# A change to a kernel

A Trainium2 kernel in Tile. Each change is traced through the code before it is run; then its result is given, and at the end why.

## The inputs

From the reference program:

~~~python
kernel_name = 'mk_cond_seq_d2_seqx_r2_c563f6'
~~~

The reference program's inputs, by name, type and shape:

~~~text
x: float32 [8, 512, 512]
cond_2048: float32 [8, 1024]
mask_BxSx1_fk1: float32 [8, 512, 1]
mask_BxS_ff1: float32 [8, 512]
L0_cond_ln_w: float32 [512]
L0_cond_ln_b: float32 [512]
L0_cond_Wq: float32 [512, 512]
L0_cond_bq: float32 [512]
L0_cond_Wk: float32 [512, 512]
L0_cond_bk: float32 [512]
L0_cond_Wv: float32 [512, 512]
L0_cond_bv: float32 [512]
L0_cond_W_emb: float32 [1024, 1024]
L0_cond_b_emb: float32 [1024]
L0_cond_ln2_w: float32 [512]
L0_cond_ln2_b: float32 [512]
L0_cond_W_out: float32 [512, 512]
L0_cond_b_out: float32 [512]
L1_cond_norm_w: float32 [512]
L1_cond_norm_b: float32 [512]
L1_cond_q_w: float32 [512, 512]
L1_cond_q_b: float32 [512]
L1_cond_k_w: float32 [512, 512]
L1_cond_k_b: float32 [512]
L1_cond_v_w: float32 [512, 512]
L1_cond_v_b: float32 [512]
L1_cond_emb_w: float32 [1024, 1024]
L1_cond_emb_b: float32 [1024]
L1_cond_sb_norm_w: float32 [512]
L1_cond_sb_norm_b: float32 [512]
L1_cond_out_w: float32 [512, 512]
L1_cond_out_b: float32 [512]
~~~

## The kernel

This version passes the check below.

~~~python
from contextlib import ExitStack
from itertools import chain, islice
import concourse.bass as bass
import concourse.tile as tile
from concourse import mybir
from concourse.masks import make_identity
from concourse._compat import with_exitstack
F32 = mybir.dt.float32
F32R = mybir.dt.float32r
AF = mybir.ActivationFunctionType
ALU = mybir.AluOpType
AX = mybir.AxisListType
B, S, D, TE = 8, 512, 512, 1024
P = 128
NC = S // P
ND = D // P
EPS = 1e-5
MASK = 1.0e6
MM = 216
TR = 107
COL = {}
_n = 0
for _l in ("L0", "L1"):
    for _k, _w in (("ln_w", 4), ("ln_b", 4), ("ln2_w", 4), ("ln2_b", 4), ("b_emb", 8)):
        COL[_l, _k] = _n
        _n += _w
for _l in ("L0", "L1"):
    COL[_l, "mask"] = _n
    _n += 32
@with_exitstack
def kernel_body(ctx: ExitStack, tc: tile.TileContext, x, cond, mask0, mask1, w0, w1, out):
    nc = tc.nc
    layers = {"L0": w0, "L1": w1}
    masks = {"L0": mask0, "L1": mask1}
    const = ctx.enter_context(tc.tile_pool(name="const", bufs=1))
    wp = ctx.enter_context(tc.tile_pool(name="wp", bufs=1))
    sb = ctx.enter_context(tc.tile_pool(name="sb", bufs=2))
    sm = ctx.enter_context(tc.tile_pool(name="sm", bufs=2))
    ps = ctx.enter_context(tc.tile_pool(name="ps", bufs=2, space=bass.MemoryType.PSUM))
    dr = ctx.enter_context(tc.tile_pool(name="dr", bufs=1, space=bass.MemoryType.DRAM))
    BUFS = {"xc": 4, "xT": 16, "v": 6, "A": 12, "hl": 2, "yT": 4, "y": 3, "aux": 1, "stk": 4}
    BANKS = {"mm": 2, "S": 2, "ST": 2, "a": 1, "d": 1}
    def big(tag, name, dtype=F32, shape=(P, 512)):
        return sb.tile(list(shape), dtype, name=name, tag=tag, bufs=BUFS[tag])
    def bank(tag, name, parts=P):
        return ps.tile([parts, 512], F32, name=name, tag=tag, bufs=BANKS[tag])
    def mm_bank(name):
        return bank("mm", name)
    def chunk(i):
        return slice(i * P, (i + 1) * P)
    full = slice(0, 512)
    ident = const.tile([P, P], F32, name="ident")
    make_identity(nc, ident)
    mhalf = const.tile([P, NC], F32, name="mhalf")
    nc.gpsimd.memset(mhalf, -0.5)
    rows = big("y", "rows", shape=(P, P))
    nc.vector.memset(rows, 0.0)
    for l in ("L0", "L1"):
        for k, n in (("ln_w", 4), ("ln_b", 4), ("ln2_w", 4), ("ln2_b", 4), ("b_emb", 8)):
            r = COL[l, k]
            nc.scalar.dma_start(rows[r : r + n, :], layers[l][k].rearrange("(r c) -> r c", c=P))
        r = COL[l, "mask"]
        nc.scalar.dma_start(rows[r : r + 32, :], masks[l].rearrange("b (c p) -> (b c) p", p=P))
    cps = mm_bank("cps")
    nc.tensor.transpose(cps[:, :P], rows, ident)
    cols = const.tile([P, P], F32, name="cols")
    nc.vector.tensor_copy(cols, cps[:, :P])
    def col(l, k, i):
        c = COL[l, k] + i
        return cols[:, c : c + 1]
    sel = const.tile([P, 2, P], F32R, name="sel")
    nc.gpsimd.memset(sel.bitcast(F32), 0.0)
    nc.gpsimd.memset(sel[0:2, 0].bitcast(F32), 1.0)
    nc.gpsimd.memset(sel[64:66, 1].bitcast(F32), 1.0)
    selq, selv = sel[:, 0, :], sel[:, 1, :]
    sel8 = const.tile([P, 8], F32, name="sel8")
    nc.vector.tensor_reduce(
        sel8, ident.rearrange("p (c b) -> p b c", c=4)[:, 0:8, :], AX.X, ALU.add
    )
    eg = const.tile([P, 4, 32], F32, name="eg")
    nc.gpsimd.memset(eg, 0.0)
    for g in range(4):
        nc.gpsimd.memset(eg[:, g, g : g + 1], 1.0)
    mbd = {}
    for l in ("L0", "L1"):
        mrow = big("y", f"mrow{l}", shape=(B, 512))
        nc.scalar.dma_start(mrow, masks[l])
        nc.vector.tensor_scalar(mrow, mrow, -1.0, MASK, ALU.add, ALU.mult)
        mhl = big("hl", f"mhl{l}", F32R, (B, 2, 512))
        nc.vector.tensor_copy(mhl[:, 0, :], mrow)
        nc.vector.tensor_tensor(mhl[:, 1, :], mrow, mhl[:, 0, :].bitcast(F32), ALU.subtract)
        mbd[l] = dr.tile([B, 2, 512], F32, name=f"mbd{l}")
        nc.scalar.dma_start(mbd[l], mhl.bitcast(F32))
    W = {"L0": {}, "L1": {}}
    def load_w(l, k):
        raw = big("stk", f"raw{l}{k}", shape=(P, ND, 512))
        nc.sync.dma_start(raw, layers[l][k].rearrange("(j p) e -> p j e", p=P))
        W[l]["raw" + k] = raw
    def split_w(l, k):
        raw = W[l]["raw" + k]
        W[l][k] = ([], [])
        for j in range(ND):
            hi = wp.tile([P, 512], F32R, name=f"{l}{k}h{j}", tag=f"{k}h{j}")
            lo = wp.tile([P, 512], F32R, name=f"{l}{k}l{j}", tag=f"{k}l{j}")
            if k == "Wo":
                nc.scalar.copy(hi, raw[:, j, :])
                nc.vector.tensor_tensor(lo, raw[:, j, :], hi.bitcast(F32), ALU.subtract)
            else:
                sc = col(l, "ln_w", j)
                nc.scalar.activation(hi, raw[:, j, :], AF.Copy, scale=sc)
                nc.vector.scalar_tensor_tensor(
                    lo, raw[:, j, :], sc, hi.bitcast(F32), ALU.mult, ALU.subtract
                )
            W[l][k][0].append(hi)
            W[l][k][1].append(lo)
    def prep_bias(l):
        w = layers[l]
        lnb32 = big("y", f"lnb32{l}", shape=(P, ND, 32))
        nc.gpsimd.memset(lnb32, 0.0)
        for j in range(ND):
            nc.gpsimd.tensor_copy(lnb32[:, j, 0:1], col(l, "ln_b", j))
        bf = big("y", f"bf{l}", shape=(96, 512))
        nc.gpsimd.memset(bf, 0.0)
        for i, k in enumerate(("bq", "bk", "bv")):
            nc.gpsimd.dma_start(bf[32 * i : 32 * i + 1, :], w[k].unsqueeze(0))
        bps = bank("a", f"bps{l}", 96)
        for i, k in ((1, "Wk"), (2, "Wv"), (0, "Wq")):
            for j in range(ND):
                nc.tensor.matmul(
                    bps[32 * i : 32 * i + 32, :],
                    lnb32[:, j, :],
                    W[l]["raw" + k][:, j, :],
                    start=(j == 0),
                    stop=(j == ND - 1),
                )
        nc.vector.tensor_tensor(bf, bps, bf, ALU.add)
        if l == "L1":
            bt = bank("S", "bt")
            for g in range(4):
                nc.tensor.transpose(bt[:, 96 * g : 96 * g + 96], bf[:, chunk(g)], ident[:96, :96])
            bc = const.tile([P, 4, 2], F32, name="bcol")
            nc.vector.tensor_copy(
                bc, bt[:, 0:384].rearrange("p (g c e) -> p g c e", g=4, c=3)[:, :, 0:2, 0]
            )
            W[l]["bcol"] = bc
        W[l]["bf"] = bf
    def prep_bias_rows(l):
        bf = W[l].pop("bf")
        bhl = const.tile([P, 512], F32R, name=f"bhl{l}", tag="bhl")
        nc.gpsimd.memset(bhl.bitcast(F32), 0.0)
        nc.vector.tensor_copy(bhl[0:96], bf)
        nc.gpsimd.memset(bhl[96:98].bitcast(F32), 1.0)
        blo = big("y", f"blo{l}", F32R, (96, 512))
        nc.vector.tensor_tensor(blo, bf, bhl[0:96].bitcast(F32), ALU.subtract)
        for i in range(3):
            nc.gpsimd.dma_start(
                bhl[32 * i + 1 : 32 * i + 2].bitcast(F32), blo[32 * i : 32 * i + 1].bitcast(F32)
            )
        W[l]["bhl"] = bhl
    def load_bo(l):
        bo = const.tile([P, 512], F32, name=f"bo{l}", tag="bo")
        nc.sync.dma_start(bo, layers[l]["bo"].partition_broadcast(P))
        W[l]["bo"] = bo
    silT = const.tile([P, 8, 32], F32, name="silT")
    def prep_cond():
        cs = big("hl", "cs", shape=(B, TE))
        nc.scalar.dma_start(cs, cond)
        nc.scalar.activation(cs, cs, AF.Silu)
        cp = mm_bank("cp")
        for kb in range(8):
            nc.tensor.transpose(cp[:, 8 * kb : 8 * kb + 8], cs[:, chunk(kb)], ident[:8, :8])
        nc.gpsimd.memset(silT, 0.0)
        nc.vector.tensor_copy(silT[:, :, 0:8], cp[:, 0:64].rearrange("p (k b) -> p k b", k=8))
    def prep_emb(l):
        ssb = []
        for h in range(2):
            ep = mm_bank(f"ep{l}{h}")
            for t in range(2):
                raw = big("stk", f"we{l}{h}{t}", shape=(P, 4, 512))
                nc.sync.dma_start(
                    raw,
                    layers[l]["W_emb"][512 * t : 512 * t + 512, 512 * h : 512 * h + 512].rearrange(
                        "(k p) e -> p k e", p=P
                    ),
                )
                for cg in range(4):
                    nc.tensor.matmul(
                        ep[32 * cg : 32 * cg + 32, :], silT[:, 4 * t + cg, :], raw[:, cg, :],
                        start=(t == 0), stop=(t == 1),
                    )
            ev = big("y", f"ev{l}{h}")
            nc.vector.tensor_copy(ev, ep)
            sp = mm_bank(f"sp{l}{h}")
            for j in range(ND):
                nc.tensor.matmul(sp[:, 8 * j : 8 * j + 8], ev[:, chunk(j)], sel8, start=True, stop=True)
            t = const.tile([P, ND, 8], F32, name=f"emb{l}{h}")
            for j in range(ND):
                nc.vector.tensor_scalar(
                    t[:, j, :], sp[:, 8 * j : 8 * j + 8], col(l, "b_emb", 4 * h + j), None, ALU.add
                )
            ssb.append(t)
        sc = const.tile([P, ND, 8], F32, name=f"sc{l}")
        sh = const.tile([P, ND, 8], F32, name=f"sh{l}")
        nc.vector.tensor_scalar(ssb[0], ssb[0], 1.0, None, ALU.add)
        for j in range(ND):
            nc.vector.tensor_scalar(sc[:, j, :], ssb[0][:, j, :], col(l, "ln2_w", j), None, ALU.mult)
            nc.vector.scalar_tensor_tensor(
                sh[:, j, :], ssb[0][:, j, :], col(l, "ln2_b", j), ssb[1][:, j, :], ALU.mult, ALU.add
            )
        W[l]["sc"], W[l]["sh"] = sc, sh
    def normalize(srcs, tag):
        s = tag[0]
        mv = sm.tile([P, NC, 2], F32, name=f"mv{tag}", tag="mv" + s)
        for c in range(NC):
            st = sm.tile([P, 6], F32, name=f"st{tag}{c}", tag="st" + s)
            nc.vector.bn_stats(st, srcs[c])
            nc.vector.bn_aggr(mv[:, c, :], st)
        ve = sm.tile([P, NC], F32, name=f"ve{tag}", tag="ve" + s)
        nc.gpsimd.tensor_scalar(ve, mv[:, :, 1], 1.0, EPS, ALU.mult, ALU.add)
        rstd = sm.tile([P, NC], F32, name=f"rs{tag}", tag="rs" + s)
        nc.gpsimd.tensor_tensor(rstd, ve, mhalf, ALU.pow)
        nm = sm.tile([P, NC], F32, name=f"nm{tag}", tag="nm" + s)
        nc.gpsimd.tensor_scalar(nm, mv[:, :, 0], -1.0, 0.0, ALU.mult, ALU.add)
        for c in range(NC):
            nc.gpsimd.tensor_scalar(
                srcs[c], srcs[c], nm[:, c : c + 1], rstd[:, c : c + 1], ALU.add, ALU.mult
            )
    st = {}
    def load_x(l, b, src):
        xs = []
        for c in range(NC):
            xt = big("xc", f"x{l}{b}{c}")
            nc.sync.dma_start(xt, src[chunk(c), :])
            xs.append(xt)
        normalize(xs, f"f{l}{b}")
        st[l, "xs", b] = xs
    def run(gen):
        for _ in gen:
            pass
    def mix(a, b, na, nb):
        a, b = iter(a), iter(b)
        live = [True, True]
        while any(live):
            for i, (g, n) in enumerate(((a, na), (b, nb))):
                for _ in range(n):
                    c = next(g, None)
                    if c is None:
                        live[i] = False
                        break
                    yield c
    def transpose_x(l, b, tag="mm"):
        xs = st.pop((l, "xs", b))
        hi, lo = [], []
        for j in range(ND):
            tp = bank(tag, f"xp{l}{b}{j}")
            for c in range(NC):
                nc.tensor.transpose(tp[:, chunk(c)], xs[c][:, chunk(j)], ident)
                yield TR
            h = big("xT", f"xh{l}{b}{j}", F32R)
            o = big("xT", f"xl{l}{b}{j}", F32R)
            nc.scalar.copy(h, tp)
            nc.vector.tensor_tensor(o, tp, h.bitcast(F32), ALU.subtract)
            hi.append(h)
            lo.append(o)
        st[l, "xT", b] = (hi, lo)
    def project(pt, left, right, lsl, rsl, extra=None):
        n = 3 * ND + (extra is not None)
        i = 0
        for a, r in ((0, 0), (0, 1), (1, 0)):
            for j in range(ND):
                nc.tensor.matmul(
                    pt, left[a][j][:, lsl], right[r][j][:, rsl], start=(i == 0), stop=(i == n - 1)
                )
                i += 1
                yield MM
        if extra is not None:
            nc.tensor.matmul(pt, extra[0], extra[1], start=False, stop=True)
            yield MM
    def values(l, b):
        vs = []
        for c in range(NC):
            vp = mm_bank(f"vp{l}{b}{c}")
            yield from project(vp, st[l, "xT", b], W[l]["Wv"], chunk(c), full, (selv, W[l]["bhl"]))
            t = big("v", f"v{l}{b}{c}")
            nc.scalar.activation(t, vp, AF.Copy, scale=col(l, "mask", 4 * b + c))
            vs.append(t)
        st[l, "v", b] = vs
    def hidden(l, b, tag="mm"):
        ys = st.pop((l, "ys", b))
        sc, sh = W[l]["sc"], W[l]["sh"]
        hh, hl = [], []
        for j in range(ND):
            tp = bank(tag, f"hp{l}{b}{j}")
            for c in range(NC):
                nc.tensor.transpose(tp[:, chunk(c)], ys[c][:, chunk(j)], ident)
                yield TR
            h = big("xT", f"hh{l}{b}{j}", F32R)
            o = big("xT", f"hl{l}{b}{j}", F32R)
            f = big("y", f"sl{l}{b}{j}")
            nc.scalar.activation(f, tp, AF.Silu, bias=sh[:, j, b : b + 1], scale=sc[:, j, b : b + 1])
            nc.vector.tensor_copy(h, f)
            nc.vector.tensor_tensor(o, f, h.bitcast(F32), ALU.subtract)
            hh.append(h)
            hl.append(o)
        st[l, "h", b] = (hh, hl)
    def output(l, b, res, dst):
        h = st.pop((l, "h", b))
        for c in range(NC):
            xr = big("y", f"xr{l}{b}{c}")
            nc.sync.dma_start(xr, res[chunk(c), :])
            nc.gpsimd.tensor_tensor(xr, xr, W[l]["bo"], ALU.add)
            op = mm_bank(f"op{l}{b}{c}")
            yield from project(op, h, W[l]["Wo"], chunk(c), full)
            nc.vector.tensor_tensor(xr, xr, op, ALU.add)
            nc.sync.dma_start(dst[chunk(c), :], xr)
    x1 = [dr.tile([S, D], F32, name=f"x1_{b}") for b in range(B)]
    def l0_k(b):
        kr = big("hl", f"kr{b}", F32R)
        nc.gpsimd.memset(kr.bitcast(F32), 0.0)
        nc.gpsimd.memset(kr[32:34].bitcast(F32), 1.0)
        nc.gpsimd.dma_start(kr[96:98].bitcast(F32), mbd["L0"][b])
        ks = sm.tile([P, 4], F32, name=f"ks{b}", tag="ks")
        ke = []
        for i in range(4):
            kp = mm_bank(f"kp{b}{i}")
            yield from project(kp, W["L0"]["Wk"], st["L0", "xT", b], chunk(i), full, (W["L0"]["bhl"][:, chunk(i)], kr))
            nm = sm.tile([P, 1], F32, name=f"km{b}{i}", tag="km")
            nc.vector.tensor_reduce(nm, kp, AX.X, ALU.max, negate=True)
            t = big("A", f"ke{b}{i}")
            nc.scalar.activation(t, kp, AF.Exp, bias=nm, accum_out=ks[:, i : i + 1])
            ke.append(t)
        rk = sm.tile([P, 4], F32, name=f"rk{b}", tag="rk")
        nc.vector.reciprocal(rk, ks)
        st["ke", b], st["rk", b] = ke, rk
    def l0_kn(b):
        ke = st.pop(("ke", b))
        kn = []
        for c in range(NC):
            tp = bank("S", f"kt{b}{c}")
            for i in range(4):
                nc.tensor.transpose(tp[:, chunk(i)], ke[i][:, chunk(c)], ident)
                yield TR
            t = big("A", f"kn{b}{c}")
            nc.scalar.copy(t, tp)
            kn.append(t)
        st["kn", b] = kn
    def l0_att(b):
        kn, vs, rk = st.pop(("kn", b)), st.pop(("L0", "v", b)), st.pop(("rk", b))
        at = bank("a", f"at{b}")
        for i in range(4):
            for c in range(NC):
                for u in range(2):
                    h = slice(P * i + 64 * u, P * i + 64 * u + 64)
                    nc.tensor.matmul(
                        at[64 * u : 64 * u + 64, 64 * i : 64 * i + 64],
                        kn[c][:, h],
                        vs[c][:, h],
                        start=(c == 0),
                        stop=(c == NC - 1),
                    )
        ab = big("hl", f"ab{b}", shape=(P, 4, 130))
        nc.gpsimd.memset(ab, 0.0)
        nc.gpsimd.memset(ab[0:64, :, 128:129], 1.0)
        nc.gpsimd.memset(ab[64:128, :, 129:130], 1.0)
        at4 = at[:, 0:256].rearrange("p (i e) -> p i e", i=4)
        for u in range(2):
            r = slice(64 * u, 64 * u + 64)
            nc.vector.tensor_tensor(
                ab[r, :, r], at4[r], rk[r].unsqueeze(2).broadcast_to([64, 4, 64]), ALU.mult
            )
        st["ab", b] = ab
    def l0_q(b):
        qe = []
        for c in range(NC):
            qp = mm_bank(f"qp{b}{c}")
            yield from project(qp, st["L0", "xT", b], W["L0"]["Wq"], chunk(c), full, (selq, W["L0"]["bhl"]))
            q3 = qp.rearrange("p (h d) -> p h d", h=8)
            qm = sm.tile([P, 8], F32, name=f"qm{b}{c}", tag="qm")
            nc.vector.tensor_reduce(qm, q3, AX.X, ALU.max)
            t = big("A", f"qe{b}{c}")
            nc.vector.tensor_tensor(
                t.rearrange("p (h d) -> p h d", h=8), q3, qm.unsqueeze(2).broadcast_to([P, 8, 64]), ALU.subtract
            )
            nc.scalar.activation(t, t, AF.Exp)
            qe.append(t)
        st["qe", b] = qe
    def l0_y(b):
        qe, ab = st.pop(("qe", b)), st.pop(("ab", b))
        qt = []
        for i in range(4):
            tp = bank("S", f"qt{b}{i}")
            for c in range(NC):
                nc.tensor.transpose(tp[:, chunk(c)], qe[c][:, chunk(i)], ident)
                yield TR
            t = big("yT", f"qT{b}{i}")
            nc.scalar.copy(t, tp)
            qt.append(t)
        ys = []
        for c in range(NC):
            y = big("xT", f"yL0{b}{c}")
            for hf in range(2):
                yp = bank("ST", f"yp{b}{c}{hf}")
                for u in range(2):
                    i = 2 * hf + u
                    nc.tensor.matmul(
                        yp[:, 130 * u : 130 * u + 130], qt[i][:, chunk(c)], ab[:, i, :], start=True, stop=True
                    )
                    yield MM
                y3 = yp[:, 0:260].rearrange("p (u e) -> p u e", u=2)
                rd = sm.tile([P, 2, 2], F32, name=f"rd{b}{c}{hf}", tag="rd")
                nc.vector.reciprocal(rd, y3[:, :, 128:130])
                nc.vector.tensor_tensor(
                    y[:, 256 * hf : 256 * hf + 256].rearrange("p (u h d) -> p u h d", u=2, h=2),
                    y3[:, :, 0:128].rearrange("p u (h d) -> p u h d", h=2),
                    rd.unsqueeze(3).broadcast_to([P, 2, 2, 64]),
                    ALU.mult,
                )
            ys.append(y)
        normalize(ys, f"bL0{b}")
        st["L0", "ys", b] = ys
    qst, kst = [], []
    def l1_init():
        for i in range(2):
            q = big("stk", f"qst{i}", F32R, (106, 4, 512))
            k = big("stk", f"kst{i}", F32R, (106, 4, 512))
            nc.gpsimd.memset(q[96:98].bitcast(F32), 1.0)
            qst.append(q)
            kst.append(k)
        kc = const.tile([8, 4], F32, name="kc")
        nc.vector.tensor_reduce(kc, ident[0:8, 0:8].rearrange("p (j t) -> p j t", t=2), AX.X, ALU.add)
        for j in range(4):
            t = big("y", f"kc{j}", F32R, (8, 512))
            nc.vector.tensor_copy(t, kc[:, j : j + 1].broadcast_to([8, 512]))
            for i in range(2):
                nc.sync.dma_start(kst[i][98:106, j, :].bitcast(F32), t.bitcast(F32))
    def l1_qk(G):
        b, g = divmod(G, 4)
        for k, bi in (("Wk", 1), ("Wq", 0)):
            pp = mm_bank(f"pp{k}{G}")
            yield from project(pp, W["L1"][k], st["L1", "xT", b], chunk(g), full)
            hl = big("hl", f"hl{k}{G}", F32R, (P, 2, 512))
            bias = W["L1"]["bcol"][:, g, bi : bi + 1]
            nc.scalar.activation(hl[:, 0, :], pp, AF.Identity, bias=bias)
            nc.vector.scalar_tensor_tensor(
                hl[:, 1, :], pp, bias, hl[:, 0, :].bitcast(F32), ALU.add, ALU.subtract
            )
            n = 98 if k == "Wk" else 96
            d = dr.tile([n, 4, 512], F32, name=f"d{k}{G}", tag=f"d{k}", bufs=8)
            order = (0, 1, 0) if k == "Wq" else (0, 0, 1)
            for i, o in enumerate(order):
                nc.sync.dma_start(
                    d[32 * i : 32 * i + 32].rearrange("p j n -> j p n"), hl[:, o, :].bitcast(F32)
                )
            if k == "Wk":
                nc.sync.dma_start(d[96:98], mbd["L1"][b].unsqueeze(1).broadcast_to([2, 4, 512]))
            st["d", k, G] = d
    def l1_stack(G):
        nc.sync.dma_start(kst[G % 2][0:98].bitcast(F32), st.pop(("d", "Wk", G)))
        nc.sync.dma_start(qst[G % 2][0:96].bitcast(F32), st.pop(("d", "Wq", G)))
    def l1_max(G):
        q, k = qst[G % 2], kst[G % 2]
        nm = sm.tile([P, NC, 4], F32, name=f"nm{G}", tag="nm4")
        for c in range(NC):
            for j in range(4):
                sp = bank("S", f"s{G}{c}{j}")
                nc.tensor.matmul(sp, q[0:98, j, chunk(c)], k[0:98, j, :], start=True, stop=True)
                nc.vector.tensor_reduce(nm[:, c, j : j + 1], sp, AX.X, ALU.max, negate=True)
                yield
        mi = sm.tile([P, NC, 4, 2], F32R, name=f"mi{G}", tag="mi")
        nc.vector.tensor_copy(mi[:, :, :, 0], nm)
        nc.vector.tensor_tensor(mi[:, :, :, 1], nm, mi[:, :, :, 0].bitcast(F32), ALU.subtract)
        mp = bank("S", f"mp{G}", 32)
        nc.tensor.transpose(mp[:, :P], mi.bitcast(F32).rearrange("p c j t -> p (c j t)"), ident)
        aux = big("aux", f"aux{G}", F32R, (32, P))
        nc.scalar.copy(aux, mp[:, :P])
        for c in range(NC):
            nc.sync.dma_start(
                q[98:106, :, chunk(c)].bitcast(F32),
                aux[8 * c : 8 * c + 8].bitcast(F32).unsqueeze(1).broadcast_to([8, 4, P]),
            )
    def l1_att(G):
        b, g = divmod(G, 4)
        q, k = qst[G % 2], kst[G % 2]
        if g == 0:
            st["den", b] = bank("d", f"den{b}")
            st["yT", b] = []
        st["yp", G] = bank("a", f"yT{G}")
        st["acc", G] = []
        for m in range(NC):
            cur = []
            for j in range(4):
                sp = bank("ST", f"t{G}{m}{j}")
                nc.tensor.matmul(sp, k[:, j, chunk(m)], q[:, j, :], start=True, stop=True)
                e = big("A", f"e{G}{m}{j}")
                nc.scalar.activation(e, sp, AF.Exp)
                cur.append(e)
                if j == 1 and m > 0:
                    l1_av(G, m - 1)
                yield
            st["e", G, m] = cur
    def l1_av(G, m):
        b, g = divmod(G, 4)
        es, yp = st.pop(("e", G, m)), st["yp", G]
        for j in range(4):
            h = 4 * g + j
            nc.tensor.matmul(
                yp[32 * j : 32 * j + 32, :],
                st["L1", "v", b][m][:, 32 * h : 32 * h + 32],
                es[j],
                start=(m == 0),
                stop=(m == NC - 1),
            )
        acc = st["acc", G]
        if m == 0:
            acc.extend(es)
        else:
            for j in range(4):
                eng = nc.vector if m == NC - 1 or (m == NC - 2 and j < 2) else nc.gpsimd
                eng.tensor_tensor(acc[j], acc[j], es[j], ALU.add)
        if m == NC - 1:
            t = big("yT", f"yTs{G}")
            nc.vector.tensor_copy(t, st.pop(("yp", G)))
            st["yT", b].append(t)
    def l1_den(G):
        b, g = divmod(G, 4)
        den = st["den", b]
        acc = st.pop(("acc", G))
        for j in range(4):
            nc.tensor.matmul(
                den[32 * j : 32 * j + 32, :], eg[:, g, :], acc[j], start=(g == 0), stop=(g == 3)
            )
    def l1_y(b):
        dn = big("y", f"dn{b}")
        nc.scalar.copy(dn, st.pop(("den", b)))
        dp = mm_bank(f"dp{b}")
        for c in range(NC):
            nc.tensor.transpose(dp[:, chunk(c)], dn[:, chunk(c)], ident)
            yield TR
        rd = sm.tile([P, NC, 4, 4], F32, name=f"rdd{b}", tag="rdd")
        d4 = dp.rearrange("p (c j r) -> p c j r", c=4, j=4)
        for c in range(NC):
            nc.vector.reciprocal(rd[:, c].rearrange("p g j -> p j g"), d4[:, c, :, 0:4])
        yT = st.pop(("yT", b))
        ys = []
        for c in range(NC):
            tp = mm_bank(f"yt{b}{c}")
            for g in range(4):
                nc.tensor.transpose(tp[:, chunk(g)], yT[g][:, chunk(c)], ident)
                yield TR
            y = big("xT", f"yL1{b}{c}")
            nc.vector.tensor_tensor(
                y.rearrange("p (h d) -> p h d", h=16),
                tp.rearrange("p (h d) -> p h d", h=16),
                rd[:, c].rearrange("p g j -> p (g j)").unsqueeze(2).broadcast_to([P, 16, 32]),
                ALU.mult,
            )
            ys.append(y)
        normalize(ys, f"bL1{b}")
        st["L1", "ys", b] = ys
    load_x("L0", 0, x[0])
    for k in ("Wk", "Wv", "Wq", "Wo"):
        load_w("L0", k)
    split_w("L0", "Wk")
    run(transpose_x("L0", 0, "S"))
    prep_bias("L0")
    prep_bias_rows("L0")
    split_w("L0", "Wv")
    split_w("L0", "Wq")
    for b in range(B + 1):
        last = b == B
        if last:
            first, second = chain(l1_qk(0), l1_qk(1)), chain(l1_qk(2), l1_qk(3))
        else:
            first, second = l0_k(b), values("L0", b)
        if b == 0:
            run(first)
            prep_cond()
            prep_emb("L0")
            split_w("L0", "Wo")
            load_bo("L0")
            run(second)
            run(l0_kn(b))
        else:
            run(mix(l0_y(b - 1), first, 4, 6))
            run(islice(second, 26 if not last else 24))
            run(mix(hidden("L0", b - 1, "S"), second, 4, 7))
            tail = output("L0", b - 1, x[b - 1], x1[b - 1])
            run(mix(l0_kn(b) if not last else values("L1", 0), tail, 4 if not last else 13, 12))
        if b + 1 < B:
            load_x("L0", b + 1, x[b + 1])
        elif not last:
            load_x("L1", 0, x1[0])
        if last:
            break
        l0_att(b)
        if b == B - 2:
            for k in ("Wk", "Wv", "Wq", "Wo"):
                load_w("L1", k)
        if b == B - 1:
            split_w("L1", "Wk")
            prep_bias("L1")
            split_w("L1", "Wv")
        nxt = transpose_x("L1", 0, "S") if b == B - 1 else transpose_x("L0", b + 1, "S")
        run(mix(nxt, l0_q(b), 4, 13))
        if b == B - 1:
            split_w("L1", "Wq")
            prep_bias_rows("L1")
        if b == 1:
            prep_emb("L1")
    split_w("L1", "Wo")
    load_bo("L1")
    l1_init()
    l1_stack(0)
    l1_stack(1)
    run(l1_max(0))
    load_x("L1", 1, x1[1])
    run(transpose_x("L1", 1))
    def filler(b):
        n = b + 1
        if n == B:
            l1_den(4 * b - 1)
            yield from l1_y(b - 1)
            yield from hidden("L1", b - 1)
            yield from output("L1", b - 1, x1[b - 1], out[b - 1])
            return
        yield from l1_qk(4 * n)
        if b > 0:
            l1_den(4 * b - 1)
            yield from mix(l1_y(b - 1), l1_qk(4 * n + 1), 4, 5)
            yield from l1_qk(4 * n + 2)
            yield from mix(hidden("L1", b - 1), l1_qk(4 * n + 3), 4, 6)
            yield from output("L1", b - 1, x1[b - 1], out[b - 1])
        else:
            for g in range(1, 4):
                yield from l1_qk(4 * n + g)
        if n + 1 < B:
            yield from mix(transpose_x("L1", n + 1), values("L1", n), 4, 13)
        else:
            yield from values("L1", n)
    NG = 4 * B
    LEAD = 3
    for b in range(B):
        n = b + 1
        if n + 1 < B:
            load_x("L1", n + 1, x1[n + 1])
        fill = filler(b)
        pre = 0.3 if n < B else 0.0
        total = (1.0 * (b > 0) * (20 * TR + 16 * TR + 48 * MM) + (n < B) * (16 * TR + 148 * MM)) / 4
        for g in range(4):
            G = 4 * b + g
            state = [0.0]
            def pump(cost):
                state[0] += cost
                while state[0] > 0:
                    c = next(fill, None)
                    if c is None:
                        break
                    state[0] -= c
            if G > 0:
                l1_av(G - 1, NC - 1)
            pump(pre * total)
            mx = l1_max(G + 1) if G + 1 < NG else iter(())
            for i, _ in enumerate(l1_att(G)):
                if i >= LEAD:
                    next(mx, None)
                    if i % 4 == 3:
                        next(mx, None)
                if i == 5 and g > 0:
                    l1_den(G - 1)
                pump((1 - pre) * total / 16)
            run(mx)
            if G + 2 < NG:
                l1_stack(G + 2)
        run(fill)
    l1_av(NG - 1, NC - 1)
    l1_den(NG - 1)
    run(l1_y(B - 1))
    run(hidden("L1", B - 1))
    run(output("L1", B - 1, x1[B - 1], out[B - 1]))
_L0 = (("ln_w", "ln_w"), ("ln_b", "ln_b"), ("Wq", "Wq"), ("bq", "bq"), ("Wk", "Wk"), ("bk", "bk"),
       ("Wv", "Wv"), ("bv", "bv"), ("W_emb", "W_emb"), ("b_emb", "b_emb"), ("ln2_w", "ln2_w"),
       ("ln2_b", "ln2_b"), ("Wo", "W_out"), ("bo", "b_out"))
_L1 = (("ln_w", "norm_w"), ("ln_b", "norm_b"), ("Wq", "q_w"), ("bq", "q_b"), ("Wk", "k_w"), ("bk", "k_b"),
       ("Wv", "v_w"), ("bv", "v_b"), ("W_emb", "emb_w"), ("b_emb", "emb_b"), ("ln2_w", "sb_norm_w"),
       ("ln2_b", "sb_norm_b"), ("Wo", "out_w"), ("bo", "out_b"))
def kernel(**inputs):
    import numpy as _np
    import concourse.bacc as _bacc
    import concourse.tile as _tile
    from concourse import mybir as _mybir
    from concourse.bass_utils import run_bass_kernel_spmd as _run
    nc = _bacc.Bacc("TRN2", target_bir_lowering=False, num_devices=1)
    arrays = {}
    def arg(name, shape=None):
        a = _np.ascontiguousarray(inputs[name])
        if shape is not None:
            a = a.reshape(shape)
        arrays[f"in_{name}"] = a
        return nc.dram_tensor(f"in_{name}", a.shape, _mybir.dt.from_np(a.dtype), kind="ExternalInput").ap()
    x = arg("x")
    cond = arg("cond_2048")
    m0 = arg("mask_BxSx1_fk1", (B, S))
    m1 = arg("mask_BxS_ff1")
    w0 = {k: arg("L0_cond_" + n) for k, n in _L0}
    w1 = {k: arg("L1_cond_" + n) for k, n in _L1}
    out = nc.dram_tensor("out_0", (B, S, D), F32, kind="ExternalOutput").ap()
    with _tile.TileContext(nc) as tc:
        kernel_body(tc, x, cond, m0, m1, w0, w1, out)
    r = _run(nc, [arrays], core_ids=[0])
    return r.results[0]["out_0"]
~~~

## The check

Each version is built for the chip and then run in the instruction-level simulator with its race detector on. The run must end, and the outputs must be finite and agree with the reference within bounds. A version can fail by a data race, a semaphore race, a deadlock, NaN or inf, wrong values, a read of memory that it has not written, or a refusal by the build. The simulator fills memory that was never written with NaN and refuses most reads of bytes that still belong to an earlier tile. Tile gives a tile its slot at its first write; tiles of one tag take their slots in the order in which the code first writes them, while other ready work may be reordered; a deadlock over slots is found when the kernel is built.

## Change 1, to the kernel above

~~~diff
--- before.py
+++ after.py
@@ -20,13 +20,11 @@
 TR = 107
 COL = {}
 _n = 0
+VECS = (("ln_w", 4), ("ln_b", 4), ("ln2_w", 4), ("ln2_b", 4), ("b_emb", 8))
 for _l in ("L0", "L1"):
-    for _k, _w in (("ln_w", 4), ("ln_b", 4), ("ln2_w", 4), ("ln2_b", 4), ("b_emb", 8)):
+    for _k, _w in VECS + (("mask", 32),):
         COL[_l, _k] = _n
         _n += _w
-for _l in ("L0", "L1"):
-    COL[_l, "mask"] = _n
-    _n += 32
 @with_exitstack
 def kernel_body(ctx: ExitStack, tc: tile.TileContext, x, cond, mask0, mask1, w0, w1, out):
     nc = tc.nc
@@ -53,18 +51,17 @@
     make_identity(nc, ident)
     mhalf = const.tile([P, NC], F32, name="mhalf")
     nc.gpsimd.memset(mhalf, -0.5)
-    rows = big("y", "rows", shape=(P, P))
-    nc.vector.memset(rows, 0.0)
-    for l in ("L0", "L1"):
-        for k, n in (("ln_w", 4), ("ln_b", 4), ("ln2_w", 4), ("ln2_b", 4), ("b_emb", 8)):
-            r = COL[l, k]
-            nc.scalar.dma_start(rows[r : r + n, :], layers[l][k].rearrange("(r c) -> r c", c=P))
-        r = COL[l, "mask"]
-        nc.scalar.dma_start(rows[r : r + 32, :], masks[l].rearrange("b (c p) -> (b c) p", p=P))
-    cps = mm_bank("cps")
-    nc.tensor.transpose(cps[:, :P], rows, ident)
-    cols = const.tile([P, P], F32, name="cols")
-    nc.vector.tensor_copy(cols, cps[:, :P])
+    cols = const.tile([P, 112], F32, name="cols")
+    def prep_cols(l, queues):
+        rows = big("y", f"rows{l}", shape=(56, P))
+        base = COL[l, "ln_w"]
+        for i, (k, n) in enumerate(VECS):
+            r = COL[l, k] - base
+            queues[i % 2].dma_start(rows[r : r + n, :], layers[l][k].rearrange("(r c) -> r c", c=P))
+        queues[1].dma_start(rows[24:56, :], masks[l].rearrange("b (c p) -> (b c) p", p=P))
+        cps = mm_bank(f"cps{l}")
+        nc.tensor.transpose(cps[:, :56], rows, ident[:56, :56])
+        nc.vector.tensor_copy(cols[:, base : base + 56], cps[:, :56])
     def col(l, k, i):
         c = COL[l, k] + i
         return cols[:, c : c + 1]
@@ -82,7 +79,7 @@
     for g in range(4):
         nc.gpsimd.memset(eg[:, g, g : g + 1], 1.0)
     mbd = {}
-    for l in ("L0", "L1"):
+    def prep_mask(l):
         mrow = big("y", f"mrow{l}", shape=(B, 512))
         nc.scalar.dma_start(mrow, masks[l])
         nc.vector.tensor_scalar(mrow, mrow, -1.0, MASK, ALU.add, ALU.mult)
@@ -113,7 +110,8 @@
                 )
             W[l][k][0].append(hi)
             W[l][k][1].append(lo)
-    def prep_bias(l):
+    ROW = {"Wq": 0, "Wk": 32, "Wv": 64}
+    def bias_begin(l):
         w = layers[l]
         lnb32 = big("y", f"lnb32{l}", shape=(P, ND, 32))
         nc.gpsimd.memset(lnb32, 0.0)
@@ -121,42 +119,41 @@
             nc.gpsimd.tensor_copy(lnb32[:, j, 0:1], col(l, "ln_b", j))
         bf = big("y", f"bf{l}", shape=(96, 512))
         nc.gpsimd.memset(bf, 0.0)
-        for i, k in enumerate(("bq", "bk", "bv")):
-            nc.gpsimd.dma_start(bf[32 * i : 32 * i + 1, :], w[k].unsqueeze(0))
-        bps = bank("a", f"bps{l}", 96)
-        for i, k in ((1, "Wk"), (2, "Wv"), (0, "Wq")):
-            for j in range(ND):
-                nc.tensor.matmul(
-                    bps[32 * i : 32 * i + 32, :],
-                    lnb32[:, j, :],
-                    W[l]["raw" + k][:, j, :],
-                    start=(j == 0),
-                    stop=(j == ND - 1),
-                )
-        nc.vector.tensor_tensor(bf, bps, bf, ALU.add)
-        if l == "L1":
-            bt = bank("S", "bt")
-            for g in range(4):
-                nc.tensor.transpose(bt[:, 96 * g : 96 * g + 96], bf[:, chunk(g)], ident[:96, :96])
-            bc = const.tile([P, 4, 2], F32, name="bcol")
-            nc.vector.tensor_copy(
-                bc, bt[:, 0:384].rearrange("p (g c e) -> p g c e", g=4, c=3)[:, :, 0:2, 0]
-            )
-            W[l]["bcol"] = bc
-        W[l]["bf"] = bf
-    def prep_bias_rows(l):
-        bf = W[l].pop("bf")
+        for k, r in ROW.items():
+            nc.scalar.dma_start(bf[r : r + 1, :], w["b" + k[1]].unsqueeze(0))
+        W[l]["lnb32"], W[l]["bf"], W[l]["bps"] = lnb32, bf, bank("a", f"bps{l}", 96)
+    def bias_fold(l, k):
+        r = slice(ROW[k], ROW[k] + 32)
+        bps, bf = W[l]["bps"], W[l]["bf"]
+        for j in range(ND):
+            nc.tensor.matmul(
+                bps[r, :], W[l]["lnb32"][:, j, :], W[l]["raw" + k][:, j, :], start=(j == 0), stop=(j == ND - 1)
+            )
+        nc.vector.tensor_tensor(bf[r], bps[r], bf[r], ALU.add)
+    def bias_rows_begin(l):
         bhl = const.tile([P, 512], F32R, name=f"bhl{l}", tag="bhl")
         nc.gpsimd.memset(bhl.bitcast(F32), 0.0)
-        nc.vector.tensor_copy(bhl[0:96], bf)
         nc.gpsimd.memset(bhl[96:98].bitcast(F32), 1.0)
-        blo = big("y", f"blo{l}", F32R, (96, 512))
-        nc.vector.tensor_tensor(blo, bf, bhl[0:96].bitcast(F32), ALU.subtract)
-        for i in range(3):
-            nc.gpsimd.dma_start(
-                bhl[32 * i + 1 : 32 * i + 2].bitcast(F32), blo[32 * i : 32 * i + 1].bitcast(F32)
-            )
         W[l]["bhl"] = bhl
+        W[l]["blo"] = big("y", f"blo{l}", F32R, (96, 512))
+    def bias_rows(l, k):
+        r = slice(ROW[k], ROW[k] + 32)
+        bf, bhl, blo = W[l]["bf"], W[l]["bhl"], W[l]["blo"]
+        nc.vector.tensor_copy(bhl[r], bf[r])
+        nc.vector.tensor_tensor(blo[r], bf[r], bhl[r].bitcast(F32), ALU.subtract)
+        nc.scalar.dma_start(
+            bhl[ROW[k] + 1 : ROW[k] + 2].bitcast(F32), blo[ROW[k] : ROW[k] + 1].bitcast(F32)
+        )
+    def bias_cols(l):
+        bt = bank("S", "bt")
+        bf = W[l]["bf"]
+        for g in range(4):
+            nc.tensor.transpose(bt[:, 96 * g : 96 * g + 96], bf[:, chunk(g)], ident[:96, :96])
+        bc = const.tile([P, 4, 2], F32, name="bcol")
+        nc.vector.tensor_copy(
+            bc, bt[:, 0:384].rearrange("p (g c e) -> p g c e", g=4, c=3)[:, :, 0:2, 0]
+        )
+        W[l]["bcol"] = bc
     def load_bo(l):
         bo = const.tile([P, 512], F32, name=f"bo{l}", tag="bo")
         nc.sync.dma_start(bo, layers[l]["bo"].partition_broadcast(P))
@@ -208,7 +205,7 @@
                 sh[:, j, :], ssb[0][:, j, :], col(l, "ln2_b", j), ssb[1][:, j, :], ALU.mult, ALU.add
             )
         W[l]["sc"], W[l]["sh"] = sc, sh
-    def normalize(srcs, tag):
+    def normalize(srcs, tag, dve=False):
         s = tag[0]
         mv = sm.tile([P, NC, 2], F32, name=f"mv{tag}", tag="mv" + s)
         for c in range(NC):
@@ -219,20 +216,26 @@
         nc.gpsimd.tensor_scalar(ve, mv[:, :, 1], 1.0, EPS, ALU.mult, ALU.add)
         rstd = sm.tile([P, NC], F32, name=f"rs{tag}", tag="rs" + s)
         nc.gpsimd.tensor_tensor(rstd, ve, mhalf, ALU.pow)
-        nm = sm.tile([P, NC], F32, name=f"nm{tag}", tag="nm" + s)
-        nc.gpsimd.tensor_scalar(nm, mv[:, :, 0], -1.0, 0.0, ALU.mult, ALU.add)
-        for c in range(NC):
+        if not dve:
+            nm = sm.tile([P, NC], F32, name=f"nm{tag}", tag="nm" + s)
+            nc.gpsimd.tensor_scalar(nm, mv[:, :, 0], -1.0, 0.0, ALU.mult, ALU.add)
+        for c in range(NC):
+            if dve:
+                nc.vector.tensor_scalar(
+                    srcs[c], srcs[c], mv[:, c, 0:1], rstd[:, c : c + 1], ALU.subtract, ALU.mult
+                )
+                continue
             nc.gpsimd.tensor_scalar(
                 srcs[c], srcs[c], nm[:, c : c + 1], rstd[:, c : c + 1], ALU.add, ALU.mult
             )
     st = {}
-    def load_x(l, b, src):
+    def load_x(l, b, src, dve=False):
         xs = []
         for c in range(NC):
             xt = big("xc", f"x{l}{b}{c}")
             nc.sync.dma_start(xt, src[chunk(c), :])
             xs.append(xt)
-        normalize(xs, f"f{l}{b}")
+        normalize(xs, f"f{l}{b}", dve)
         st[l, "xs", b] = xs
     def run(gen):
         for _ in gen:
@@ -557,15 +560,24 @@
             ys.append(y)
         normalize(ys, f"bL1{b}")
         st["L1", "ys", b] = ys
-    load_x("L0", 0, x[0])
-    for k in ("Wk", "Wv", "Wq", "Wo"):
+    prep_cols("L0", (nc.sync, nc.scalar))
+    load_x("L0", 0, x[0], dve=True)
+    load_w("L0", "Wk")
+    bias_begin("L0")
+    prep_mask("L0")
+    prep_cond()
+    for k in ("Wv", "Wq", "Wo"):
         load_w("L0", k)
     split_w("L0", "Wk")
+    bias_rows_begin("L0")
+    bias_fold("L0", "Wk")
+    bias_rows("L0", "Wk")
     run(transpose_x("L0", 0, "S"))
-    prep_bias("L0")
-    prep_bias_rows("L0")
-    split_w("L0", "Wv")
-    split_w("L0", "Wq")
+    load_x("L0", 1, x[1])
+    for k in ("Wv", "Wq"):
+        split_w("L0", k)
+        bias_fold("L0", k)
+        bias_rows("L0", k)
     for b in range(B + 1):
         last = b == B
         if last:
@@ -574,47 +586,57 @@
             first, second = l0_k(b), values("L0", b)
         if b == 0:
             run(first)
-            prep_cond()
-            prep_emb("L0")
+            run(second)
+            run(l0_kn(b))
             split_w("L0", "Wo")
             load_bo("L0")
-            run(second)
-            run(l0_kn(b))
         else:
             run(mix(l0_y(b - 1), first, 4, 6))
+            if last:
+                l1_init()
+                l1_stack(0)
+                l1_stack(1)
             run(islice(second, 26 if not last else 24))
             run(mix(hidden("L0", b - 1, "S"), second, 4, 7))
             tail = output("L0", b - 1, x[b - 1], x1[b - 1])
-            run(mix(l0_kn(b) if not last else values("L1", 0), tail, 4 if not last else 13, 12))
-        if b + 1 < B:
-            load_x("L0", b + 1, x[b + 1])
-        elif not last:
-            load_x("L1", 0, x1[0])
+            if not last:
+                run(mix(l0_kn(b), tail, 4, 12))
+            else:
+                load_x("L1", 1, x1[1])
+                tail = mix(values("L1", 0), tail, 13, 12)
+                run(mix(l1_max(0), mix(transpose_x("L1", 1), tail, 4, 25), 1, 6))
         if last:
             break
+        if b == B - 1:
+            load_x("L1", 0, x1[0])
+        elif b > 0:
+            load_x("L0", b + 1, x[b + 1])
         l0_att(b)
+        if b == 0:
+            prep_emb("L0")
         if b == B - 2:
             for k in ("Wk", "Wv", "Wq", "Wo"):
                 load_w("L1", k)
         if b == B - 1:
+            bias_begin("L1")
             split_w("L1", "Wk")
-            prep_bias("L1")
+            bias_fold("L1", "Wk")
             split_w("L1", "Wv")
+            bias_fold("L1", "Wv")
+            bias_fold("L1", "Wq")
+            bias_cols("L1")
         nxt = transpose_x("L1", 0, "S") if b == B - 1 else transpose_x("L0", b + 1, "S")
         run(mix(nxt, l0_q(b), 4, 13))
         if b == B - 1:
             split_w("L1", "Wq")
-            prep_bias_rows("L1")
+            bias_rows_begin("L1")
+            bias_rows("L1", "Wv")
         if b == 1:
+            prep_cols("L1", (nc.sync, nc.sync))
+            prep_mask("L1")
             prep_emb("L1")
     split_w("L1", "Wo")
     load_bo("L1")
-    l1_init()
-    l1_stack(0)
-    l1_stack(1)
-    run(l1_max(0))
-    load_x("L1", 1, x1[1])
-    run(transpose_x("L1", 1))
     def filler(b):
         n = b + 1
         if n == B:
~~~

### Trace

**Step 1. The hunks.**
- COL: `VECS` is shared, and the mask columns follow each layer's vectors.
- `cols` is [P,112]; `prep_cols` uses a 56-row `y` tile and an `mm` bank per layer.
- `prep_mask` becomes a function (tags `y`, `hl`, a DRAM tile).
- `prep_bias` and its rows are split into `bias_begin`, `bias_fold`, `bias_rows_begin`, `bias_rows`, `bias_cols` (tags `y`, `a`, `S`, `bhl`).
- `normalize` gains a VectorE path.
- The prologue is reordered and `load_x("L0", 1, ...)` is early.
- Main loop: `prep_emb("L0")` follows `l0_att(0)`; `l1_init` and both `l1_stack` calls move into trip `b == 8`, ahead of `hidden`; `load_x("L1",1)`, `transpose_x("L1",1)` and `l1_max(0)` are mixed with the tail. The L1 vector and mask preparation moves to `b == 1`.

**Step 2. COL and `prep_cols`.** Do the indices agree? The VECS widths sum to 24, so L0 is 0..23 with mask 24..55, and L1 is 56..79 with mask 80..111. `base` is 0 or 56. The rows written are 0..23 by the vectors and `rows[24:56, :]` by the mask, so all 56 are written without the removed memset. The transpose with `ident[:56, :56]` yields 56 columns, and 112 suffice. L1's half is written at `b == 1`, before `prep_emb("L1")`, its first reader. This is consistent.

**Step 3. Bias.** `"b" + k[1]` gives bq, bk, bv at rows 0, 32, 64, the old order. Each fold starts its group with `start=(j == 0)` in its own 32-partition quadrant, and the Trainium skill's PSUM page makes the zero region the bank times the quadrants written, so Wv's start does not clear Wk's bits. The VectorE add reads one PSUM and one SBUF input. `bhl` is zeroed whole, then given 32-row pieces and one lo row each. L1 calls `bias_rows` for Wv alone, and its `bhl` is used only with `selv` (rows 64:66); the other rows are zero. `bias_cols` follows all three folds. The values hold.

**Step 4. Prologue slots.** Tag `y` has 3: rowsL0, lnb32, bf, then mrow after rowsL0 is read, then blo after mrow. lnb32, bf and blo are held together until the Wq fold and rows, with no other `y` write between. Tag `hl` has 2: mhlL0, cs, then kr0 in a freed one. Tag `xc`: x1's four tiles follow the transposes of x0. `elif b > 0` skips trip 0, so x[1] is loaded once and x[2] at `b == 1`. Nothing blocks here.

**Step 5. `normalize` with `dve=True`.** (x − mean)·rstd, two fp32 per-partition scalars, SBUF to SBUF. `nm` is not read on that path. Legal and right.

**Step 6. Moved `prep_emb("L0")`.** Its `sc`, `sh` are first read by `hidden("L0", 0)` in trip 1, after the call. The stk slots it needs are free, since `split_w("L0","Wo")` comes before it. At `b == 1`, mhlL1 takes the `hl` slot beside ab1 and is freed by its DMA before kr2. Closed.

**Step 7. Does `l1_init` find four `stk` slots in trip 8?** BUFS gives `"stk": 4`. At `b == 6` the loop `for k in ("Wk", "Wv", "Wq", "Wo"): load_w("L1", k)` fills all four. Wk, Wv and Wq are split in trip 7, and their folds are there too, so three slots come free. raw Wo is read only by `split_w("L1", "Wo")`, which still stands after the loop, while `l1_init` now runs inside it. `l1_init` writes q0, q1 (memsets), then in the j loop k0 and k1. q0, q1 and k0 take the three free slots; k1 needs raw Wo's.

**Step 8. Can `split_w("L1","Wo")` simply run ahead of its place?** It writes `wp` tiles tagged `Woh{j}` and `Wol{j}`, with the pool's `bufs=1`. Those slots hold L0's Wo until its last readers, the projections in `output("L0", 7, ...)`. So k1 waits for that output to finish. Output needs `hidden("L0", 7, "S")`.

**Step 9. Does `hidden` depend on k1?** It takes `f = big("y", f"sl...")`. Before it in code order, `l1_init` writes four `y` tiles kc0..kc3, each read by `nc.sync.dma_start(kst[i][98:106, j, :]...)` for i = 0 and i = 1. With `"y": 3`, kc0, kc1 and kc2 take the slots, and each stays held until its DMA into k1 is made. kc3 then has no slot, and the first `sl` tile comes after kc3 in the tag's order. So: `sl` waits for kc3, kc3 waits for kc0's release, kc0 waits for the write to k1, k1 waits for raw Wo, raw Wo waits for the Wo split, the split waits for L0's Wo to be released by output, output waits for `hidden`, and `hidden` waits for `sl`. The cycle is closed. Reordering ready work does not help, since each edge is a slot or a data dependence.

**Step 10. The tail mix, independently.** Before it, xT holds L1 batch 0's eight tiles (live until `values("L1", 0)` ends) and hidden's eight: 16 of 16. `transpose_x("L1", 1)` uses tag `mm`, with 2 banks. First-write order with counts 4, 25 and 13, 12 is xp0, vp0, op0, xp1, vp1, op1, ... xp0 is emptied only into xh0 and xl0, which need xT slots; every xT tile is still read at c = 3 of values or output. vp0 and op0 pass through the second bank, then xp1 takes it. vp1 has no bank, so c = 3 is never reached. A second cycle, also independent of timing.

**Step 11. Remaining moves.** `load_x("L1", 1, x1[1])` reads a DRAM tile written in trip 2, and the xc tiles of L1 batch 0 were transposed in trip 7. `l1_stack(0)` and `(1)` follow `l1_qk(0)` and `(1)`. `l1_max(0)` needs q0 and k0 only. No other fault is seen.

**Step 12. Weighing.** Arithmetic, indices and operand legality hold. Two slot cycles stand: the stk, Wo and y cycle of steps 7 to 9, and the xT and mm cycle of step 10. Both are certain on every schedule, the first being met earlier in code order. Slots are assigned while building, so the forecast is a deadlock found by the build, before any value is computed.

Verdict before the run: it deadlocks (chance of passing: 3 in 100).

### Result

The version deadlocked.

~~~text
DeadlockException: Deadlock detected!
Tile boL1_5524 (needed by I-5525, InstDMACopy from kernel.py::159) is waiting for a slot of tag 'bo' of pool 'const' (bufs=1); all of that tag's slots are held by boL0_512.
Tile L1Woh0_5508 (needed by I-5510, InstTensorCopy from kernel.py::103) is waiting for a slot of tag 'Woh0' of pool 'wp' (bufs=1); all of that tag's slots are held by L0Woh0_496.
Tile L1Woh1_5512 (needed by I-5514, InstTensorCopy from kernel.py::103) is waiting for a slot of tag 'Woh1' of pool 'wp' (bufs=1); all of that tag's slots are held by L0Woh1_500.
Tile L1Woh2_5516 (needed by I-5518, InstTensorCopy from kernel.py::103) is waiting for a slot of tag 'Woh2' of pool 'wp' (bufs=1); all of that tag's slots are held by L0Woh2_504.
Tile L1Woh3_5520 (needed by I-5522, InstTensorCopy from kernel.py::103) is waiting for a slot of tag 'Woh3' of pool 'wp' (bufs=1); all of that tag's slots are held by L0Woh3_508.
Tile xL120_5526 (needed by I-5527, InstDMACopy from kernel.py::236) is waiting for a slot of tag 'xc' of pool 'sb' (bufs=4); all of that tag's slots are held by xL110_5245, xL111_5247, xL112_5249, xL113_5251.
Tile kst1_5095 (needed by I-5102, InstDMACopy from kernel.py::438) is waiting for a slot of tag 'stk' of pool 'sb' (bufs=4); all of that tag's slots are held by kst0_5092, qst0_5091, qst1_5094, rawL1Wo_4131.
Tile kc3_5111 (needed by I-5112, InstTensorCopy from kernel.py::436) is waiting for a slot of tag 'y' of pool 'sb' (bufs=3); all of that tag's slots are held by kc0_5099, kc1_5103, kc2_5107.
Tile hpL072_5206 (needed by I-5207, InstMatmult from kernel.py::298) is waiting for a slot of tag 'S' of pool 'ps' (bufs=2); all of that tag's slots are held by hpL070_5153, hpL071_5179.
If the tiles on a line above must be live at the same time, raise bufs= for their tag or give some of them another tag.
  line 729, in kernel: with _tile.TileContext(nc) as tc:
~~~

## Trying a fix

Steps 7 to 9 found it: kst1_5095 waits on rawL1Wo_4131, kc3_5111 on kc0_5099 to kc2_5107, and L1Woh0_5508 to L1Woh3_5520 on L0's Wo. The second stack pair must follow the Wo split; step 10's transposes must follow the tail; `l1_max` should yield a non-None cost for `mix`.

~~~diff
--- before.py
+++ after.py
@@ -423,18 +423,16 @@
         st["L0", "ys", b] = ys
     qst, kst = [], []
-    def l1_init():
-        for i in range(2):
-            q = big("stk", f"qst{i}", F32R, (106, 4, 512))
-            k = big("stk", f"kst{i}", F32R, (106, 4, 512))
-            nc.gpsimd.memset(q[96:98].bitcast(F32), 1.0)
-            qst.append(q)
-            kst.append(k)
-        kc = const.tile([8, 4], F32, name="kc")
+    def l1_init(i):
+        q = big("stk", f"qst{i}", F32R, (106, 4, 512))
+        k = big("stk", f"kst{i}", F32R, (106, 4, 512))
+        nc.gpsimd.memset(q[96:98].bitcast(F32), 1.0)
+        qst.append(q)
+        kst.append(k)
+        kc = const.tile([8, 4], F32, name=f"kcol{i}", tag="kc")
         nc.vector.tensor_reduce(kc, ident[0:8, 0:8].rearrange("p (j t) -> p j t", t=2), AX.X, ALU.add)
         for j in range(4):
-            t = big("y", f"kc{j}", F32R, (8, 512))
+            t = big("y", f"kc{i}{j}", F32R, (8, 512))
             nc.vector.tensor_copy(t, kc[:, j : j + 1].broadcast_to([8, 512]))
-            for i in range(2):
-                nc.sync.dma_start(kst[i][98:106, j, :].bitcast(F32), t.bitcast(F32))
+            nc.sync.dma_start(k[98:106, j, :].bitcast(F32), t.bitcast(F32))
     def l1_qk(G):
         b, g = divmod(G, 4)
@@ -469,5 +467,5 @@
                 nc.tensor.matmul(sp, q[0:98, j, chunk(c)], k[0:98, j, :], start=True, stop=True)
                 nc.vector.tensor_reduce(nm[:, c, j : j + 1], sp, AX.X, ALU.max, negate=True)
-                yield
+                yield MM
         mi = sm.tile([P, NC, 4, 2], F32R, name=f"mi{G}", tag="mi")
         nc.vector.tensor_copy(mi[:, :, :, 0], nm)
@@ -594,7 +592,6 @@
             run(mix(l0_y(b - 1), first, 4, 6))
             if last:
-                l1_init()
+                l1_init(0)
                 l1_stack(0)
-                l1_stack(1)
             run(islice(second, 26 if not last else 24))
             run(mix(hidden("L0", b - 1, "S"), second, 4, 7))
@@ -605,5 +602,6 @@
                 load_x("L1", 1, x1[1])
                 tail = mix(values("L1", 0), tail, 13, 12)
-                run(mix(l1_max(0), mix(transpose_x("L1", 1), tail, 4, 25), 1, 6))
+                run(mix(l1_max(0), tail, 1, 6))
+                run(transpose_x("L1", 1))
         if last:
             break
@@ -638,4 +636,6 @@
     split_w("L1", "Wo")
     load_bo("L1")
+    l1_init(1)
+    l1_stack(1)
     def filler(b):
         n = b + 1
~~~

The early pair takes two of the three free `stk` slots, so kc tiles release `y` and `hidden` and `output` can end; the Wo split then frees the slot for the second pair. The transposes of batch 1 meet 16 freed `xT` slots. `l1_max(0)` reads only pair 0. The risk left is a fault in the reordered prologue or layer preparation that the deadlock hid, such as a race or a wrong value; the traced indices make that unlikely. Chance of passing: 86 in 100.

The patched version passed the check.

The run confirms that the patched version builds and passes every comparison in the simulator; it was not run on a chip. The patch cures the slot fault, but gives up preparing pair 1 inside trip 8 and mixing batch 1's transposes with the tail. No run tested these moves apart. "should yield a non-None cost" was not shown necessary: bare yields also suffice here, since the tail's 100 costs at 6 a round give `l1_max(0)` its 17 calls.

## Why change 1 failed

The deciding rule, stated with the check, is that tiles of one tag are first written in code order and that a tile needs a free slot at its first write. Reordering ready work cannot let the `sl` tiles pass a blocked `kc` tile. Before the change `l1_init()` stood after trip 8 and after `split_w("L1", "Wo")`, so layer 0's `hidden` and `output` never waited behind it, and the last raw weight had a reader ahead of the new `stk` tiles.

On a chip. The build stops while the instructions are being ordered, so no program exists and nothing reaches a chip.

The trace in hindsight. The forecast of a deadlock was right, and steps 7 to 9 decided it. Step 3 has one false phrase, "the other rows are zero": `bhl[96:98]` is set to 1.0, harmlessly, because `selv` is nonzero only in rows 64 to 65. Step 10's second cycle recounts correctly (8 + 8 `xT` tiles, 2 `mm` banks, counts 4 and 25), but it was not run apart from the first. The patched version lacks it, because `transpose_x("L1", 1)` comes after the whole tail mix.

To carry over. When an allocation in a slot-limited tag moves earlier, list which old tile still holds each slot and whether its last reader now stands behind work that needs the new tile. Include small staging tiles of a shared tag that stay held by their consumers.
